# A change to a kernel

A Trainium2 kernel in raw Bass. Each change is traced through the code before it is run; then its result is given, and at the end why.

## The inputs

The reference program's inputs, by name, type and shape:

~~~text
L0_attn_hidden_states: float32 [4, 512, 512]
L0_attn_q_weight: float32 [512, 512]
L0_attn_q_scale: float32 [512]
L0_attn_k_weight: float32 [128, 512]
L0_attn_k_scale: float32 [128]
L0_attn_v_weight: float32 [128, 512]
L0_attn_v_scale: float32 [128]
L0_attn_o_weight: float32 [512, 512]
L0_attn_o_scale: float32 [512]
L0_ffn_w1: float32 [1792, 512]
L0_ffn_mean_w1: float32 [1792, 512]
L0_ffn_w2: float32 [512, 1792]
L0_ffn_mean_w2: float32 [512, 1792]
L0_ffn_w3: float32 [1792, 512]
L0_ffn_mean_w3: float32 [1792, 512]
~~~

## The kernel

This version passes the check below. Parts that the changes do not touch are left out, as marked.

~~~python
import numpy as np
import concourse.bass as bass
from concourse import mybir
from contextlib import ExitStack
FP32 = mybir.dt.float32
FP32R = mybir.dt.float32r
BF16 = mybir.dt.bfloat16
I32 = mybir.dt.int32
I8 = mybir.dt.int8
ALU = mybir.AluOpType
ACT = mybir.ActivationFunctionType
AX = mybir.AxisListType
P = 128
BATCH, SEQ, HID = 4, 512, 512
HEADS, KV_HEADS = 32, 8
HEAD_DIM = HID // HEADS
REP = HEADS // KV_HEADS
GROUPS = BATCH * KV_HEADS
INTER = 1792
KT = HID // P
TT = SEQ // P
NT = BATCH * TT
IT = INTER // P
QT, KTILE, VTILE, OT = 0, 4, 5, 6
WTILES = 10
# ... lines 26 to 30 left out
ROWS = 3 * HEAD_DIM
SHIFTED = ROWS + 2
HALF = 64
J_ORDER = (0, 2, 1, 3)
# ... lines 35 to 47 stand in the diff
def settle(eng):
    eng.nop(nofuse=True)
Y_RING = 2
RING = 4
class Chain:
    def __init__(self, eng, sem):
        self.eng, self.sem, self.base, self.k, self.saved = eng, sem, 0, 0, 0
    def link(self, ins):
        ins.then_inc(self.sem, 1)
        self.k += 1
        self.eng.wait_ge(self.sem, self.base + self.k)
# ... lines 59 to 64 left out
def decoder_layer(nc, x, q_w, q_s, k_w, k_s, v_w, v_s, o_w, o_s, w1, m1, w2, m2, w3, m3, out):
    ctx = ExitStack()
    def sem(name):
        return ctx.enter_context(nc.semaphore(name))
# ... lines 69 to 74 left out
    fac_dram = nc.dram_tensor("factors", [2, WTILES, P], FP32, kind="Internal").ap()
    u_dram = nc.dram_tensor("weighted_values", [BATCH, KT, 2 * REP, 2 * HEAD_DIM, SEQ], FP32, kind="Internal").ap()
    rec_dram = nc.dram_tensor("reciprocals", [BATCH, HEADS, SEQ], FP32, kind="Internal").ap()
    x1_dram = nc.dram_tensor("residual", [NT, P, HID], FP32, kind="Internal").ap()
# ... lines 79 to 83 left out
    signs_o = keep("signs_o", [P, KT, HID], FP32R)
    fac_row = keep("fac_row", [P, 2, KT, P])
# ... lines 86 to 88 left out
    mid = region(until_c)
    stage = [mid(f"stage{p}", [P, 3, HID]) for p in range(RING)]
    wn, mn = stage[0::2], stage[1::2]
    v_sb = mid("v_sb", [P, GROUPS, TT, HEAD_DIM])
    dacc = mid("dacc", [P, 3, HID])
# ... lines 94 to 100 stand in the diff
    with ExitStack() as scope:
        sb = region(scope)
        w_nat = sb("w_nat", [P, WTILES, HID])
        w_sgn = sb("w_sgn", [P, WTILES, HID], BF16)
    probs = [mid(f"probs{s}", [P, REP, SEQ]) for s in range(TT)]
    mid("below_late", [P, 1280])
    with ExitStack() as scope:
        sb = region(scope)
        xn = sb("xn", [P, TT, HID])
        signs = sb("signs_qkv", [P, KT, BIT_IN], FP32R)
        scl = sb("scl", [P, WTILES])
        wstat = sb("wstat", [P, 6, WTILES])
        stats = sb("stats", [P, NT, 6])
# ... lines 114 to 120 stand in the diff
        q_lo = [sb(f"q_lo{s}", [P, SEQ], FP32R) for s in range(Q_RING)]
        g_mask = [sb(f"g_mask{p}", [P, SEQ], I32) for p in range(2)]
        g_alt = [sb(f"g_alt{p}", [P, SEQ]) for p in range(2)]
# ... lines 124 to 132 left out
    fxh = late("fxh", [P, KT, SEQ], FP32R)
    fxl = late("fxl", [P, KT, SEQ], FP32R)
    an = late("an", [P, TT, HID])
    ah = late("ah", [P, KT, SEQ], FP32R)
    al = late("al", [P, KT, SEQ], FP32R)
    x1 = late("x1", [P, TT, HID])
    oy = late("oy", [P, SEQ])
    o_mask = late("o_mask", [P, SEQ], I32)
    o_alt = late("o_alt", [P, SEQ])
# ... lines 142 to 146 left out
    with ExitStack() as scope:
        sb = region(scope)
        sb("below_sgn", [P, 2144])
        sgn = sb("sgn", [P, IT, 3, HID], I8)
    with ExitStack() as scope:
        sb = region(scope)
# ... lines 153 to 156 left out
    psum = ctx.enter_context(nc.psum_tensor("psum", [P, 8, 512], FP32))
    BANK = [psum[:, i, :] for i in range(8)]
    x_in = sems("x_in", BATCH)
# ... lines 160 to 162 left out
    wstat_ok = sem("wstat_ok")
# ... lines 164 to 166 left out
    fac_out = sem("fac_out")
    fac_in = sem("fac_in")
    facc_init = sem("facc_init")
    stat_ch = sem("stat_ch")
    rstd_ok = sem("rstd_ok")
    dve_ch = sem("dve_ch")
    xn_ok = sem("xn_ok")
    xT_ok = sem("xT_ok")
    xe_ok = sem("xe_ok")
    xh_ok = sem("xh_ok")
    xl_ok = sem("xl_ok")
# ... lines 178 to 185 left out
    v_ok = sem("v_ok")
    slot_in = sems("slot_in", 4)
    slot_init = sem("slot_init")
    vs_ok = sem("vs_ok")
# ... lines 190 to 194 left out
    shift_in = sems("shift_in", 4)
    t_mm = sem("t_mm")
    exp_ok = sem("exp_ok")
    pv_mm = sem("pv_mm")
# ... lines 199 to 213 left out
    o_mm = sem("o_mm")
    oy_ok = sem("oy_ok")
# ... lines 216 to 226 left out
    coeff_ok = sem("coeff_ok")
# ... lines 228 to 245 left out
    WEIGHT_SETS = ((QT, 4), (KTILE, 2), (OT, 4))
    NI = len(ITEMS)
    LAST_G = GROUPS - 1
    GATE, UP, DOWN = 0, 1, 2
    NORM_STEP = KT + TT
    LAG = 4
    MT = KTILE + 2
# ... lines 253 to 267 stand in the diff
    SLOT_LOADS = 4 * 16
    STORES = 3 * 16
    def stored(b, i):
        return STORES * ((5 * b + i) // Q_RING + 1)
    def load_group(eng, g, s, done):
        for h in range(2):
            eng.dma_start(q_slot[s][HALF * h:HALF * h + ROWS].bitcast(FP32),
                          q_dram[g, 2 * h:2 * h + 2].rearrange("j r t -> r j t")).then_inc(done, 16)
            eng.dma_start(k_slot[s][HALF * h:HALF * h + ROWS].bitcast(FP32), k_dram[g]).then_inc(done, 16)
# ... lines 277 to 283 stand in the diff
            return "item", b, ITEM_AT.index(at)
        if at == VT_AT:
            return "vT", b
        return None
    ring_users = [("max", 0)]
    for g in range(GROUPS):
        for kt in range(TT):
            ring_users += [("score", g, kt, j) for j in J_ORDER[:3]]
            if kt == 1 and g < LAST_G:
# ... lines 293 to 296 left out
    ring_place = {user: n for n, user in enumerate(ring_users)}
    def ring_bank(user):
        return RING3[ring_place[user] % len(RING3)]
    def score_number(g, kt, j):
        return 16 * g + 4 * kt + J_ORDER.index(j)
    def ring_free(eng, user):
        n = ring_place[user] - len(RING3)
        if n < 0:
            return
        kind, *which = ring_users[n]
        if kind == "max":
            eng.wait_ge(sh_lo, which[0] + 1)
        elif kind == "score":
            eng.wait_ge(exp_ok, score_number(*which) + 1)
        elif kind == "xT":
# ... lines 312 to 317 stand in the diff
    def _(sp):
        def load_tokens(b):
            sp.dma_start(xn[:], x[b].rearrange("(t p) c -> p t c", p=P)).then_inc(x_in[b], 16)
        def store_item(b, i):
            c = 5 * b + i
            m = ITEMS[i]
            hi, lo = q_hi[c % Q_RING][:].bitcast(FP32), q_lo[c % Q_RING][:].bitcast(FP32)
            g = KV_HEADS * b + 2 * m
            def place(r):
                if i == 0:
                    return k_dram[KV_HEADS * b:KV_HEADS * (b + 1), r:r + HEAD_DIM, :]
                return q_dram[g:g + 2, :, r:r + HEAD_DIM, :].rearrange("g j d t -> (g j) d t")
            sp.wait_ge(qh_ok, c + 1)
            sp.dma_start(place((0, HEAD_DIM)[i == 0]), hi).then_inc(part_out[c % Q_RING], 16)
            sp.dma_start(place((HEAD_DIM, 2 * HEAD_DIM)[i == 0]), hi).then_inc(part_out[c % Q_RING], 16)
            sp.wait_ge(ql_ok, c + 1)
            sp.dma_start(place((2 * HEAD_DIM, 0)[i == 0]), lo).then_inc(part_out[c % Q_RING], 16)
        def group_stored(g):
            b, m = g // KV_HEADS, g % KV_HEADS // 2
            for i in (0, 1 + m):
                sp.wait_ge(part_out[(5 * b + i) % Q_RING], stored(b, i))
        load_tokens(0)
        sp.wait_ge(w_in[1], 32)
        sp.dma_start(w_nat[:, OT:, :], o_w.rearrange("(t p) c -> p t c", p=P)).then_inc(w_in[2], 16)
        sp.wait_ge(xT_ok, KT)
# ... lines 343 to 376 stand in the diff
            sp.dma_start(dst[:, 2, :].rearrange("p (t c) -> p t c", c=P),
                         sources[2][:, bass.ds(e * P, P)].rearrange("(t p) c -> p t c", p=P)).then_inc(done, 16)
        def load_sums(b):
            settle(sp)
            for k in range(KT):
                sp.dma_start(sums[2 * REP * TT * k:2 * REP * TT * (k + 1)],
                             u_dram[bass.ds(b, 1), k, :, HEAD_DIM, :].rearrange("o r (q t) -> (o r) q t", q=TT)
                             ).then_inc(sums_in, 16)
        def load_batch(b):
            sp.dma_start(x1[:], x[bass.ds(b, 1)].rearrange("o (t p) c -> (o p) t c", p=P)).then_inc(x_again, 16)
            for kt in range(KT):
                sp.dma_start(an[:, kt, :], u_dram[bass.ds(b, 1), kt].rearrange("o r c t -> (o r) c t")[:, 0:HEAD_DIM, :]
                             ).then_inc(an_in, 16)
        def load_reciprocals(b):
# ... lines 391 to 395 left out
            for kt in range(KT):
                heads = rec_dram[bass.ds(b, 1), 2 * REP * kt:2 * REP * (kt + 1), :].rearrange("o h t -> (o h) t")
                sp.dma_start(al[:, kt, :].bitcast(FP32), heads.unsqueeze(1).to_broadcast([2 * REP, HEAD_DIM, SEQ])
# ... lines 399 to 403 left out
            load_tile(e, wn[e % 2], (w1, w3, w2), fw_in[e % 2])
            load_tile(e, mn[e % 2], (m1, m3, m2), fw_in[e % 2])
        for e in range(2):
# ... lines 407 to 445 stand in the diff
        def store_residual(b):
            sp.wait_ge(x1_ok, 4 * (b + 1))
            settle(sp)
# ... lines 449 to 453 left out
        for p in range(2):
            sp.wait_ge(u_out[p], 16 * GROUPS // 2)
# ... lines 456 to 466 left out
        with sp.Fori(0, BATCH - 1) as b:
# ... lines 468 to 474 left out
            sp.wait_ge(o_mm, 4 * (b + 1))
# ... lines 476 to 483 left out
        sp.wait_ge(out_done, 64 * BATCH)
    @block.gpsimd
    def _(pool):
# ... lines 487 to 495 left out
        def token_factor(b):
            pool.wait_ge(stat_ch, 9 * (b + 1))
            c = slice(TT * b, TT * (b + 1))
            nc.gpsimd.tensor_tensor(rstd[:, c], ve[:, c], half[:, c], ALU.pow).then_inc(rstd_ok, 1)
        token_factor(0)
        pool.wait_ge(rstd_ok, 1)
        for s in range(4):
# ... lines 503 to 532 stand in the diff
            pool.wait_ge(yq_ok, n + 1)
            if i == 1:
                pool.wait_ge(vT_mm, b)
# ... lines 536 to 538 left out
            nc.gpsimd.tensor_scalar(mask, y, wstat[:, 4, m:m + 1], 0.0, ALU.mult, ALU.is_equal).then_inc(mask_ok, 1)
        def split_item(b, i):
# ... lines 541 to 546 left out
            nc.gpsimd.tensor_tensor(q_lo[c % Q_RING][:], g_alt[n % 2][:], q_hi[c % Q_RING][:].bitcast(FP32), ALU.subtract
                                    ).then_inc(ql_ok, 1)
        def difference(e):
            pool.wait_ge(fw_in[e % 2], 96 * (e // 2 + 1))
            nc.gpsimd.tensor_tensor(wn[e % 2][:], wn[e % 2][:], mn[e % 2][:], ALU.subtract).then_inc(fd_ok, 1)
        def add_magnitude(e):
            pool.wait_ge(fabs_ok, 3 * (e + 1))
            positive(pool, facc_ok, e)
# ... lines 555 to 568 stand in the diff
                    if at == ITEM_AT[i] + GUARD_LAG:
                        guard_item(b + 1, i)
                    if at == ITEM_AT[i] + PRED_LAG and i < 5:
# ... lines 572 to 577 left out
        for g in range(GROUPS):
# ... lines 579 to 601 left out
    def _(act):
# ... lines 603 to 608 left out
        for src, t0, tiles in ((q_s, QT, 4), (k_s, KTILE, 1), (v_s, VTILE, 1), (o_s, OT, 4)):
            act.dma_start(scl[:, t0:t0 + tiles], src.rearrange("(t p) -> p t", p=P),
                          allow_slow_non_contiguous=True).then_inc(scl_in, 16)
        def sign_tile(m):
            nc.scalar.activation(w_sgn[:, m, :], w_nat[:, m, :], ACT.Sign, scale=wstat[:, 2, m:m + 1]).then_inc(sgn_ok, 1)
        def signs_out(m):
# ... lines 615 to 617 left out
            nc.scalar.activation(dst, src, ACT.Copy).then_inc(signs_ok, 1)
        for n, (t0, tiles) in enumerate(WEIGHT_SETS[:2]):
            act.wait_ge(wstat_ok, n + 1)
# ... lines 621 to 624 left out
        act.wait_ge(wstat_ok, 4)
        def scale_item(b, i, bank):
# ... lines 627 to 629 left out
            nc.scalar.activation(yq[n % 2][:], BANK[bank], ACT.Copy, scale=wstat[:, 3, ITEMS[i]:ITEMS[i] + 1]).then_inc(yq_ok, 1)
        def hi_item(i):
# ... lines 632 to 634 left out
            nc.scalar.activation(q_hi[i % Q_RING][:], g_alt[i % 2][:], ACT.Copy).then_inc(qh_ok, 1)
        def values_out(b, bank):
            act.wait_ge(vT_mm, b + 1)
            nc.scalar.activation(v_sb[:, KV_HEADS * b:KV_HEADS * (b + 1), :, :],
                                 BANK[bank].rearrange("p (t h d) -> p h t d", t=TT, d=HEAD_DIM), ACT.Copy).then_inc(v_ok, 1)
        for kt in range(KT):
            act.wait_ge(xT_ok, kt + 1)
            nc.scalar.activation(xh[:, kt, :], BANK[kt], ACT.Copy).then_inc(xh_ok, 1)
# ... lines 643 to 647 left out
        act.wait_ge(wstat_ok, 3)
        for m in range(OT, WTILES):
            sign_tile(m)
        for m in range(OT, WTILES):
            signs_out(m)
        def beside_out(user):
            kind, b, *which = user
            bank = ring_bank(user)
# ... lines 656 to 669 stand in the diff
            positive(act, o_mm, 4 * b)
            nc.scalar.activation(ah[:, kt, :], an[:, kt, :], ACT.Copy).then_inc(ah_ok, 1)
        def hi_norm(b, kt):
            act.wait_ge(x2T_mm, 4 * b + kt + 1)
            positive(act, u_mm, IT * b)
            nc.scalar.activation(fxh[:, kt, :], BANK[norm_bank(b, kt)], ACT.Copy).then_inc(fxh_ok, 1)
        def act_slice(g, kt):
            for j in J_ORDER:
# ... lines 678 to 681 left out
                        beside_out(beside(g, kt))
                act.wait_ge(t_mm, score_number(g, kt, j) + 1)
                if j == 0:
# ... lines 685 to 693 stand in the diff
                    act.wait_ge(fd_ok, e + 1)
                    nc.scalar.activation(sgn[:, e, k, :], wn[e % 2][:, k, :], ACT.Sign).then_inc(fsgn_ok, 1)
                if 3 <= k < 6:
                    nc.scalar.activation(mn[e % 2][:, k - 3, :], wn[e % 2][:, k - 3, :], ACT.Abs).then_inc(fabs_ok, 1)
        def copy_u(g):
            act.wait_ge(pv_mm, 4 * g + 4)
            if g >= 2:
                act.wait_ge(u_out[g % 2], 16 * (g // 2))
            nc.scalar.activation(u_sb[g % 2][:], BANK[6], ACT.Copy).then_inc(u_ok, 1)
        for g in range(GROUPS):
            for kt in range(TT):
                act_slice(g, kt)
        copy_u(LAST_G)
        def weights_out(e):
            for k, dst in enumerate((w1T, w3T, w2T)):
                act.wait_ge(wT_mm, 3 * e + k + 1)
                nc.scalar.activation(dst[:, e, :], BANK[3 * (e % 2) + k], ACT.Copy).then_inc(wT_ok, 1)
        for p in range(2):
            act.wait_ge(u_out[p], 16 * GROUPS // 2)
# ... lines 713 to 719 left out
        def hi_gate_up(n, src, parity):
            if n is not None:
                act.wait_ge(u_mm, n - 1)
            for k, w in enumerate((w1T, w3T)):
                nc.scalar.activation(wh[parity][:, k, :], w[:, bass.ds(src, 1), :].rearrange("p o c -> p (o c)"),
                                     ACT.Copy).then_inc(wh_ok, 1)
        def act_tile(b, e, nxt, p):
# ... lines 727 to 729 left out
            nc.scalar.activation(gate[:], BANK[GATE], ACT.Silu).then_inc(silu_ok, 1)
            act.wait_ge(h_ok, CREDIT + n + 1)
            act.wait_ge(d_mm, CREDIT + n - 1)
            nc.scalar.activation(hh[p][:], gate[:], ACT.Copy).then_inc(hh_ok, 1)
# ... lines 734 to 751 left out
    def _(dve):
# ... lines 753 to 756 left out
        chain = Chain(dve, dve_ch)
        def token_stats(b, t):
            if t == 0:
                dve.wait_ge(x_in[b], 16)
            v.bn_stats(stats[:, TT * b + t, :], xn[:, t, :]).then_inc(stat_ch, 1)
        def token_means(b):
            dve.wait_ge(stat_ch, 9 * b + TT)
            for t in range(TT * b, TT * (b + 1)):
                v.bn_aggr(mv[:, t, :], stats[:, t, :]).then_inc(stat_ch, 1)
            dve.wait_ge(stat_ch, 9 * b + 2 * TT)
            c = slice(TT * b, TT * (b + 1))
            v.tensor_scalar(ve[:, c], mv[:, c, 1], EPS, None, ALU.add).then_inc(stat_ch, 1)
        def weight_scales(n):
# ... lines 770 to 774 left out
            v.reciprocal(wstat[:, 2, c], wstat[:, 1, c]).then_inc(wstat_ok, 1)
        def output_scales(c):
# ... lines 777 to 779 left out
            v.tensor_scalar(wstat[:, 3, c], wstat[:, 5, c], -FLT_MAX, FLT_MAX, ALU.max, ALU.min).then_inc(wstat_ok, 1)
# ... lines 781 to 785 left out
        dve.wait_ge(rstd_ok, 1)
        for t in range(TT):
            v.tensor_scalar(xn[:, t, :], xn[:, t, :], mv[:, t, 0:1], rstd[:, t:t + 1], ALU.subtract, ALU.mult).then_inc(xn_ok, 1)
# ... lines 789 to 792 left out
        dve.wait_ge(wstat_ok, 5)
        def select_item(b, i):
# ... lines 795 to 797 left out
            v.copy_predicated(g_alt[n % 2][:], g_mask[n % 2][:], yq[n % 2][:]).then_inc(yg_ok, 1)
        def guard(i):
# ... lines 800 to 804 left out
            v.tensor_scalar(mask, y, wstat[:, 4, m:m + 1], 0.0, ALU.mult, ALU.is_equal).then_inc(mask_ok, 1)
# ... lines 806 to 808 left out
        def lo_item(i):
            dve.wait_ge(qh_ok, i + 1)
            v.tensor_tensor(q_lo[i % Q_RING][:], g_alt[i % 2][:], q_hi[i % Q_RING][:].bitcast(FP32), ALU.subtract).then_inc(ql_ok, 1)
        for kt in range(KT):
            dve.wait_ge(xh_ok, kt + 1)
            v.tensor_tensor(xl[:, kt, :], BANK[kt], xh[:, kt, :].bitcast(FP32), ALU.subtract).then_inc(xl_ok, 1)
        for i in range(NI):
            guard(i)
        def maxima(nn):
            g, q, jj = nn // 8, nn % 8 // 2, nn % 2
            dve.wait_ge(s_mm, nn + 1)
            pair = psum[:, 2 * jj:2 * jj + 2, :]
            column = nmx[g % 2][:].rearrange("p (h j t) -> p h j t", h=2, j=2)[:, :, jj, q]
            v.tensor_reduce(column, pair, AX.X, ALU.max, negate=True).then_inc(s_max, 1)
# ... lines 823 to 829 stand in the diff
            v.scalar_tensor_tensor(shift[g % 2][:, 1, :], src, -SHIFT_MAX, shift[g % 2][:, 0, :].bitcast(FP32),
                                   ALU.max, ALU.subtract).then_inc(sh_lo, 1)
        def invert_sums(b):
            dve.wait_ge(sums_in, 64 * (b + 1))
            v.reciprocal(sums[:], sums[:]).then_inc(rec_ok, 1)
        def attended(b, kt):
            if kt == 0:
                dve.wait_ge(an_in, 128 * (b + 1))
            v.tensor_tensor(an[:, kt, :], an[:, kt, :], al[:, kt, :].bitcast(FP32), ALU.mult).then_inc(aT_ok, 1)
        def lo_attended(b, kt):
            dve.wait_ge(ah_ok, 4 * b + kt + 1)
            v.tensor_tensor(al[:, kt, :], an[:, kt, :], ah[:, kt, :].bitcast(FP32), ALU.subtract).then_inc(al_ok, 1)
        def lo_norm(b, kt):
# ... lines 843 to 865 stand in the diff
                last = v.bn_aggr(mv2[:, t, :], st2[:, t, :])
            chain.link(last)
            v.tensor_scalar(ve2[:], mv2[:, :, 1], EPS, None, ALU.add).then_inc(ve2_ok, 1)
            dve.wait_ge(rstd2_ok, b + 1)
            dve.wait_ge(al_ok, 4 * (b + 1))
            for t in range(TT):
                v.tensor_scalar(an[:, t, :], x1[:, t, :], mv2[:, t, 0:1], rstd2[:, t:t + 1],
# ... lines 873 to 882 stand in the diff
            b, at = g // KV_HEADS, 4 * (g % KV_HEADS) + kt
            n = 8 * g + 2 * kt + S_AHEAD
# ... lines 885 to 913 stand in the diff
                split_shift(0)
        for g in range(GROUPS):
            for kt in range(TT):
                dve_slice(g, kt)
        second_norm(0, c_chain)
        dve.wait_ge(coeff_ok, 1)
        dve.wait_ge(fsgn_ok, 3 * IT)
        for e in range(IT):
            slot = e % RING
            dve.wait_ge(m_in[slot], 48 * (e // RING + 1))
            for k in range(3):
                v.scalar_tensor_tensor(stage[slot][:, k, :], sgn[:, e, k, :], coeff[:, k:k + 1], stage[slot][:, k, :],
                                       ALU.mult, ALU.add).then_inc(w_ok, 1)
            if e in NORM_TILES:
                n = 2 * NORM_TILES.index(e)
                lo_norm(0, n)
                lo_norm(0, n + 1)
        def lo_gate_up(done, src, parity):
            for k, w in enumerate((w1T, w3T)):
                dve.wait_ge(wh_ok, done + k + 1)
                v.tensor_tensor(wl[parity][:, k, :], w[:, bass.ds(src, 1), :].rearrange("p o c -> p (o c)"),
                                wh[parity][:, k, :].bitcast(FP32), ALU.subtract).then_inc(wl_ok, 1)
        def dve_tile(b, e, src, nxt, p):
# ... lines 937 to 939 left out
            v.tensor_tensor(gate[:], gate[:], BANK[UP], ALU.mult).then_inc(h_ok, 1)
            dve.wait_ge(hh_ok, n + 1)
            v.tensor_tensor(hl[p][:], gate[:], hh[p][:].bitcast(FP32), ALU.subtract).then_inc(hl_ok, 1)
            dve.wait_ge(dh_ok, n + 1)
            v.tensor_tensor(dl[p][:], w2T[:, bass.ds(src, 1), :].rearrange("p o c -> p (o c)"),
                            dh[p][:].bitcast(FP32), ALU.subtract).then_inc(dl_ok, 1)
            if nxt is not None:
                lo_gate_up(2 * (n + 2), nxt, p)
        def results(b):
            dve.wait_ge(d_mm, CREDIT + IT * (b + 1))
            dve.wait_ge(res_in, 16 * (b + 1))
            for t in range(TT):
                v.tensor_tensor(res[:, t, :], BANK[DOWN + t], res[:, t, :], ALU.add).then_inc(res_ok, 1)
# ... lines 953 to 979 left out
    def _(pe):
        pe.nop(nofuse=True).then_inc(d_mm, CREDIT)
        mm, tr = nc.tensor.matmul, nc.tensor.transpose
        pe.wait_ge(const_ok, 5)
        def transpose_signs(m):
            pe.wait_ge(sgn_ok, m + 1)
            positive(pe, signs_ok, m - 3)
            for kt in range(KT):
                last = tr(BANK[m % 4].bitcast(BF16)[:, kt * P:(kt + 1) * P], w_sgn[:, m, kt * P:(kt + 1) * P], ident16[:])
            last.then_inc(sgnT_ok, 1)
        def transpose_tokens(b, kt, bank):
            for t in range(TT):
                last = tr(BANK[bank][:, t * P:(t + 1) * P], xn[:, t, kt * P:(kt + 1) * P], ident[:])
            last.then_inc(xT_ok, 1)
        def project_item(b, i, bank):
            m = ITEMS[i]
            w = slice(m * P, (m + 1) * P)
            for kt in range(KT):
                mm(BANK[bank], signs[:, kt, w], xh[:, kt, :], start=(kt == 0), stop=False)
                last = mm(BANK[bank], signs[:, kt, w], xl[:, kt, :], start=False, stop=(kt == KT - 1))
            last.then_inc(q_mm, 1)
        def transpose_values_in(b, bank):
            n = NI * (b + 1)
            pe.wait_ge(yg_ok, n)
            for t in range(TT):
                last = tr(BANK[bank][:, t * P:(t + 1) * P], g_alt[(n - 1) % 2][:, t * P:(t + 1) * P], ident[:])
            last.then_inc(vT_mm, 1)
        for m in range(OT):
            transpose_signs(m)
        pe.wait_ge(signs_ok, OT)
        pe.wait_ge(xn_ok, TT)
        for kt in range(KT):
            transpose_tokens(0, kt, kt)
        pe.wait_ge(xl_ok, KT)
        for i in range(NI):
            positive(pe, yq_ok, i - 2)
            project_item(0, i, 4 + i % 3)
        transpose_values_in(0, 7)
        for m in range(OT, WTILES):
            transpose_signs(m)
# ... lines 1020 to 1029 stand in the diff
                transpose_tokens(b, which[0], ring_bank(user))
            elif kind == "item":
                if which[0] == 0:
                    pe.wait_ge(xl_ok, KT * (b + 1))
                project_item(b, which[0], ring_bank(user))
            else:
                transpose_values_in(b, ring_bank(user))
        def scores(nn):
            g, q, jj = nn // 8, nn % 8 // 2, nn % 2
            s = g % 4
            if nn % 8 == 0:
                pe.wait_ge(slot_in[s], SLOT_LOADS * (g // 4 + 1))
            positive(pe, s_max, nn - 1)
            for h in (1, 0):
                rows = slice(HALF * h, HALF * h + ROWS)
                last = mm(BANK[2 * jj + h], q_slot[s][rows, jj, q * P:(q + 1) * P], k_slot[s][rows, :], start=True, stop=True)
            last.then_inc(s_mm, 1)
        def transpose_maxima(g):
            pe.wait_ge(s_max, 8 * g + 8)
            ring_free(pe, ("max", g))
            tr(BANK[ring_bank(("max", g))][0:REP * TT, 0:P], nmx[g % 2][:], ident[:]).then_inc(mT_ok, 1)
# ... lines 1051 to 1057 stand in the diff
            mm(BANK[ring_bank(("score", g, kt, j))], k_slot[s][rows, kt * P:(kt + 1) * P], q_slot[s][rows, jj, :],
               start=True, stop=True).then_inc(t_mm, 1)
        def weigh_values(g, kt):
            pe.wait_ge(exp_ok, 16 * g + 4 * kt + 4)
            if kt == 0:
# ... lines 1063 to 1080 stand in the diff
            if kt == 0:
                pe.wait_ge(xn2_ok, 4 * (b + 1))
                pe.wait_ge(oy_ok, 4 * (b + 1))
            if kt >= 2:
                if isinstance(b, int):
                    pe.wait_ge(fxl_ok, kt - 1)
                else:
                    pe.wait_ge((silu_ok, h_ok)[kt - 2], CREDIT + IT * b)
            for t in range(TT):
                last = tr(BANK[norm_bank(b, kt)][:, t * P:(t + 1) * P], an[:, t, kt * P:(kt + 1) * P], ident[:])
# ... lines 1091 to 1097 stand in the diff
                scores(n + 1)
            shifted_scores(g, kt, J_ORDER[1])
            shifted_scores(g, kt, J_ORDER[2])
            if kt > 0:
                weigh_values(g, kt - 1)
            elif g > 0:
                weigh_values(g - 1, TT - 1)
            if kt == 1 and g < LAST_G:
                transpose_maxima(g + 1)
# ... lines 1107 to 1119 stand in the diff
                transpose_maxima(0)
        for g in range(GROUPS):
            for kt in range(TT):
                pe_slice(g, kt)
        weigh_values(LAST_G, TT - 1)
        pe.wait_ge(u_ok, GROUPS)
        for e in range(IT):
            for k in range(3):
                pe.wait_ge(w_ok, 3 * e + k + 1)
                if e == 1 and k == 0:
                    pe.wait_ge(oy_ok, TT)
                if e >= 2:
                    pe.wait_ge(wT_ok, 3 * (e - 2) + k + 1)
                for t in range(TT):
                    last = tr(BANK[3 * (e % 2) + k][:, t * P:(t + 1) * P], stage[e % RING][:, k, t * P:(t + 1) * P], ident[:])
                last.then_inc(wT_mm, 1)
# ... lines 1136 to 1144 left out
        def gate_up(n, p, start=None):
            for k, (bank, used, done) in enumerate(((GATE, silu_ok, g_mm), (UP, h_ok, u_mm))):
                pe.wait_ge(wl_ok, 2 * n + k + 1)
                pe.wait_ge(used, CREDIT + n)
                for kt in range(KT):
                    c = slice(kt * P, (kt + 1) * P)
                    last = three(BANK[bank], wh[p][:, k, c], wl[p][:, k, c], fxh[:, kt, :], fxl[:, kt, :],
                                 kt == 0, kt == KT - 1)
                last.then_inc(done, 1)
        def down(n, p, first, final):
            pe.wait_ge(dl_ok, n + 1)
            pe.wait_ge(hl_ok, CREDIT + n + 1)
            for t in range(TT):
                c = slice(t * P, (t + 1) * P)
                last = three(BANK[DOWN + t], hh[p][:, c], hl[p][:, c], dh[p][:], dl[p][:], first, final)
            last.then_inc(d_mm, 1)
        with pe.Fori(0, BATCH - 1) as b:
            pe.wait_ge(fxl_ok, 4 * (b + 1))
            for e in range(IT):
                gate_up(IT * b + e, e % 2)
                if e == 1:
                    pe.wait_ge(res_ok, CREDIT + 4 * b)
# ... lines 1167 to 1173 stand in the diff
        n = IT * (BATCH - 1)
        pe.wait_ge(fxl_ok, 4 * BATCH)
        gate_up(n, 0)
        gate_up(n + 1, 1)
        pe.wait_ge(res_ok, CREDIT + 4 * (BATCH - 1))
# ... lines 1179 to 1183 left out
        down(IT * BATCH - 1, 1, False, True)
# ... lines 1185 to 1188 left out
_OUTS = [((BATCH, SEQ, HID), "float32")]
# ... lines 1190 to 1206 left out
~~~

## The check

Each version is built for the chip and then run in the instruction-level simulator with its race detector on. The run must end, and the outputs must be finite and agree with the reference within bounds. A version can fail by a data race, a semaphore race, a deadlock, NaN or inf, wrong values, a read of memory that it has not written, or a refusal by the build. The simulator fills memory that was never written with NaN and refuses most reads of bytes that still belong to an earlier tile.

## Change 1, to the kernel above

~~~diff
--- before.py
+++ after.py
@@ -35,13 +35,16 @@
 RING3 = (4, 5, 7)
 ITEMS = (KTILE, QT, QT + 1, QT + 2, QT + 3, VTILE)
 SLICES = KV_HEADS * TT
-STATS_AT, AGGR_AT, NORM_AT, XT_AT, SPLIT_AT = 0, 4, 5, 8, 9
-ITEM_AT = tuple(13 + 2 * i for i in range(len(ITEMS)))
-GUARD_LAG, PRED_LAG = 1, 4
-VT_AT = 28
+XT_AT, SPLIT_AT, STATS_AT, AGGR_AT = 0, 1, 12, 16
+NORM_AT = (24, 26, 28, 30)
+ITEM_AT = tuple(5 + 3 * i for i in range(len(ITEMS)))
+GUARD_LAG, PRED_LAG = 1, 3
+VT_AT = 24
+INVERT_AT, ATTENDED_AT, PROJECT_AT, PROJECT_EVERY = 4, 10, 16, 4
 DIFF_AT = tuple(range(1, 112, 8))
 SIGN_LAG, ABS_LAG, SUM_LAG = 2, 5, 8
 Q_RING = 3
+V_SLOTS = 3
 def positive(eng, sem, value):
     if not isinstance(value, int) or value > 0:
         eng.wait_ge(sem, value)
@@ -94,7 +97,7 @@
     yq = [mid(f"yq{s}", [P, SEQ]) for s in range(Y_RING)]
     q_slot = [mid(f"q_slot{s}", [P, 2, SEQ], FP32R) for s in range(4)]
     k_slot = [mid(f"k_slot{s}", [P, SEQ], FP32R) for s in range(4)]
-    v_slot = [mid(f"v_slot{s}", [P, TT, 32]) for s in range(2)]
+    v_slot = [mid(f"v_slot{s}", [P, TT, 32]) for s in range(V_SLOTS)]
     nmx = [mid(f"nmx{s}", [P, REP * TT]) for s in range(2)]
     shift = [mid(f"shift{s}", [REP * TT, 2, P], FP32R) for s in range(2)]
     u_sb = [mid(f"u_sb{s}", [P, SEQ]) for s in range(2)]
@@ -114,7 +117,6 @@
         mv = sb("mv", [P, NT, 2])
         ve = sb("ve", [P, NT])
         rstd = sb("rstd", [P, NT])
-        xT = [sb(f"xT{p}", [P, SEQ]) for p in range(2)]
         xh = sb("xh", [P, KT, SEQ], FP32R)
         xl = sb("xl", [P, KT, SEQ], FP32R)
         q_hi = [sb(f"q_hi{s}", [P, SEQ], FP32R) for s in range(Q_RING)]
@@ -253,15 +255,9 @@
     CREDIT = 4
     S_AHEAD = 14
     S_USES = GROUPS * 8
-    SUMS_STEP = (0, 3)
-    ATTENDED_STEP = (2, 0)
-    SPLIT_STEP = (2, 1)
-    MEANS_STEP = (2, 1)
-    PROJECT_STEPS = [(2, 2), (2, 3), (3, 0), (3, 1)]
+    TOTALS_SLICE, MEANS_SLICE, COEFF_SLICE = 119, 121, 122
     NORM_TILES = (1, 2)
     MEAN_BANK = 0
-    def att_bank(b, n):
-        return n if isinstance(b, int) else 6 + n % 2
     def norm_bank(b, n):
         return (6, 7, 6, 7)[n] if isinstance(b, int) else (6, 7, GATE, UP)[n]
     block = ctx.enter_context(nc.Block())
@@ -277,7 +273,8 @@
     def beside(g, kt):
         b, at = g // KV_HEADS + 1, 4 * (g % KV_HEADS) + kt
         if b == BATCH:
-            return None
+            t = (at - PROJECT_AT) // PROJECT_EVERY
+            return ("project", t) if at in range(PROJECT_AT, SLICES, PROJECT_EVERY) else None
         if XT_AT <= at < XT_AT + KT:
             return "xT", b, at - XT_AT
         if at in ITEM_AT:
@@ -312,6 +309,8 @@
             eng.wait_ge(xe_ok, 4 * (which[0] - 1) + which[1] + 1)
         elif kind == "item":
             eng.wait_ge(yq_ok, NI * which[0] + which[1] + 1)
+        elif kind == "project":
+            eng.wait_ge(oy_ok, which[0] + 1)
         else:
             eng.wait_ge(v_ok, which[0] + 1)
     @block.sync
@@ -343,34 +342,35 @@
         load_tokens(1)
         store_item(0, 0)
         store_item(0, 1)
-        sp.wait_ge(slot_init, 10)
+        sp.wait_ge(slot_init, 8 + V_SLOTS)
         for g in range(2):
             group_stored(g)
             load_group(sp, g, g, slot_in[g])
         store_item(0, 2)
-        store_item(0, 3)
-        store_item(0, 4)
-        group_stored(2)
-        load_group(sp, 2, 2, slot_in[2])
-        sp.wait_ge(wstat_ok, 5)
-        sp.dma_start(fac_dram.rearrange("a w p -> p a w"), wstat[:, 3:5, :],
-                     allow_slow_non_contiguous=True).then_inc(fac_out, 16)
-        sp.wait_ge(fac_out, 16)
-        sp.dma_start(fac_row[:].rearrange("p a t c -> p a (t c)"),
-                     fac_dram[:, OT:].rearrange("a w p -> a (w p)").unsqueeze(0).to_broadcast([P, 2, KT * P])
-                     ).then_inc(fac_in, 16)
+        def load_factors():
+            sp.wait_ge(wstat_ok, 5)
+            sp.dma_start(fac_dram.rearrange("a w p -> p a w"), wstat[:, 3:5, :],
+                         allow_slow_non_contiguous=True).then_inc(fac_out, 16)
+        def spread_factors():
+            sp.wait_ge(fac_out, 16)
+            sp.dma_start(fac_row[:].rearrange("p a t c -> p a (t c)"),
+                         fac_dram[:, OT:].rearrange("a w p -> a (w p)").unsqueeze(0).to_broadcast([P, 2, KT * P])
+                         ).then_inc(fac_in, 16)
         def load_shift(g, s):
             for part, ready in enumerate((sh_hi, sh_lo)):
+                r = ROWS + part
                 sp.wait_ge(ready, g + 1)
-                for h in range(2):
-                    r = HALF * h + ROWS + part
-                    sp.dma_start(q_slot[s][r:r + 1].bitcast(FP32).rearrange("o j (t c) -> o (j t) c", c=P),
-                                 shift[s % 2][8 * h:8 * h + 8, part, :].bitcast(FP32)).then_inc(shift_in[s], 16)
+                sp.dma_start(q_slot[s][r:P:HALF].bitcast(FP32).rearrange("h j (t c) -> h (j t) c", c=P),
+                             shift[s % 2][:, part, :].bitcast(FP32)).then_inc(shift_in[s], 16)
         def store_values(g, s):
             sp.wait_ge(u_ok, g + 1)
             sp.dma_start(u_dram.rearrange("b k r c t -> (b k r c) t")[bass.ds(P * g, P)], u_sb[s % 2][:]
                          ).then_inc(u_out[s % 2], 16)
         load_shift(0, 0)
+        group_stored(2)
+        load_group(sp, 2, 2, slot_in[2])
+        store_item(0, 3)
+        store_item(0, 4)
         def load_tile(e, dst, sources, done):
             for k in range(2):
                 sp.dma_start(dst[:, k, :], sources[k][bass.ds(e * P, P), :]).then_inc(done, 16)
@@ -407,39 +407,43 @@
             load_difference(e)
         def sp_group(g):
             b, at = divmod(4 * g, SLICES)
-            first, last = g == 0, g >= GROUPS - 4
             s = g % 4
-            if b + 1 < BATCH:
-                for i in range(5):
-                    if at <= ITEM_AT[i] + 6 < at + 4:
-                        store_item(b + 1, i)
+            if g < LAST_G:
+                load_shift(g + 1, (s + 1) % 4)
             if g + 3 < GROUPS:
                 positive(sp, t_mm, 16 * g)
                 group_stored(g + 3)
                 load_group(sp, g + 3, (s + 3) % 4, slot_in[(s + 3) % 4])
-            if g < LAST_G:
-                load_shift(g + 1, (s + 1) % 4)
+            if g > 0:
+                store_values(g - 1, s + 3)
+            if b + 1 < BATCH:
+                for i in range(5):
+                    if at <= ITEM_AT[i] + PRED_LAG + 3 < at + 4:
+                        store_item(b + 1, i)
+            if b + 2 < BATCH and at == XT_AT + 4:
+                sp.wait_ge(xl_ok, KT * (b + 2))
+                load_tokens(b + 2)
             for e in range(2, IT):
                 if 4 * g - 2 < DIFF_AT[e - 2] + SUM_LAG + 1 <= 4 * g + 2:
                     load_difference(e)
-            if b + 2 < BATCH and at == XT_AT + 4:
-                sp.wait_ge(xT_ok, KT * (b + 2))
-                load_tokens(b + 2)
-            if last and s == 0:
+            if g == 3:
+                load_factors()
+            if g == 5:
+                spread_factors()
+            if b == BATCH - 1 and at == 0:
                 for p in range(2):
                     sp.wait_ge(u_out[p], 16 * KV_HEADS // 2)
                 load_sums(0)
+                sp.wait_ge(v_ok, BATCH)
                 load_batch(0)
-            if last and s == 1:
+            if b == BATCH - 1 and at == 4:
                 load_reciprocals(0)
-            if last and s >= 2:
-                if s == 2:
+            if g >= GROUPS - 2:
+                if g == GROUPS - 2:
                     sp.wait_ge(facc_ok, IT)
                     sp.wait_ge(fsgn_ok, 3 * IT)
                 for e in range(2 * (s - 2), 2 * (s - 1)):
                     load_tile(e, stage[e], (m1, m3, m2), m_in[e])
-            if not first:
-                store_values(g - 1, s + 3)
         for g in range(GROUPS):
             sp_group(g)
         store_values(LAST_G, 3)
@@ -503,30 +507,34 @@
             for h in range(2):
                 nc.gpsimd.memset(k_slot[s][HALF * h + 32:HALF * h + HALF].bitcast(FP32), 1.0).then_inc(slot_init, 1)
         pool.wait_ge(slot_init, 8)
-        for s in range(2):
+        for s in range(V_SLOTS):
             nc.gpsimd.memset(v_slot[s][:, :, HEAD_DIM:], 1.0).then_inc(slot_init, 1)
         nc.gpsimd.memset(dacc[:], 0.0).then_inc(facc_init, 1)
         def fill_values(g):
-            nc.gpsimd.tensor_copy(v_slot[g % 2][:, :, 0:HEAD_DIM], v_sb[:, g, :, :]).then_inc(vs_ok, 1)
-        pool.wait_ge(slot_init, 10)
+            nc.gpsimd.tensor_copy(v_slot[g % V_SLOTS][:, :, 0:HEAD_DIM], v_sb[:, g, :, :]).then_inc(vs_ok, 1)
+        def norm_tokens(b, t):
+            n = TT * b + t
+            if t == 0:
+                token_factor(b)
+                pool.wait_ge(rstd_ok, b + 1)
+            nc.gpsimd.tensor_scalar(xn[:, t, :], xn[:, t, :], mv[:, n, 0:1], rstd[:, n:n + 1],
+                                    ALU.subtract, ALU.mult).then_inc(xn_ok, 1)
+        pool.wait_ge(slot_init, 8 + V_SLOTS)
         pool.wait_ge(facc_init, 1)
         pool.wait_ge(v_ok, 1)
         fill_values(0)
         fill_values(1)
-        def norm_tokens(b):
-            token_factor(b)
-            pool.wait_ge(rstd_ok, b + 1)
-            for t in range(TT):
-                n = TT * b + t
-                nc.gpsimd.tensor_scalar(xn[:, t, :], xn[:, t, :], mv[:, n, 0:1], rstd[:, n:n + 1],
-                                        ALU.subtract, ALU.mult).then_inc(xn_ok, 1)
+        for t in range(TT):
+            norm_tokens(1, t)
         def split_tokens(b, kt):
             pool.wait_ge(xe_ok, 4 * (b - 1) + kt + 1)
             if kt == 0:
                 pool.wait_ge(q_mm, NI * b)
-            nc.gpsimd.tensor_copy(xh[:, kt, :], xT[kt % 2][:]).then_inc(xh_ok, 1)
+            raw = xn[:, :, kt * P:(kt + 1) * P]
+            hi, lo = [part[:, kt, :].rearrange("p (t c) -> p t c", c=P) for part in (xh, xl)]
+            nc.gpsimd.tensor_copy(hi, raw).then_inc(xh_ok, 1)
             pool.wait_ge(xh_ok, 4 * b + kt + 1)
-            nc.gpsimd.tensor_tensor(xl[:, kt, :], xT[kt % 2][:], xh[:, kt, :].bitcast(FP32), ALU.subtract).then_inc(xl_ok, 1)
+            nc.gpsimd.tensor_tensor(lo, raw, hi.bitcast(FP32), ALU.subtract).then_inc(xl_ok, 1)
         def guard_item(b, i):
             n, m = NI * b + i, ITEMS[i]
             y, alt, mask = yq[n % 2][:], g_alt[n % 2][:], g_mask[n % 2][:]
@@ -555,14 +563,14 @@
             nc.gpsimd.tensor_tensor(dacc[:], dacc[:], mn[e % 2][:], ALU.add).then_inc(facc_ok, 1)
         def pool_slice(g, kt):
             b, at = g // KV_HEADS, 4 * (g % KV_HEADS) + kt
-            if kt == 1 and 0 < g < LAST_G:
-                pool.wait_ge(pv_mm, 4 * g)
-                if (g + 1) % KV_HEADS == 0:
-                    pool.wait_ge(v_ok, (g + 1) // KV_HEADS + 1)
-                fill_values(g + 1)
+            if kt == 2 and g + 2 < GROUPS:
+                positive(pool, pv_mm, 4 * g)
+                if (g + 2) % KV_HEADS == 0:
+                    pool.wait_ge(v_ok, (g + 2) // KV_HEADS + 1)
+                fill_values(g + 2)
+            if b + 2 < BATCH and at in NORM_AT:
+                norm_tokens(b + 2, NORM_AT.index(at))
             if b + 1 < BATCH:
-                if at == NORM_AT:
-                    norm_tokens(b + 1)
                 if SPLIT_AT <= at < SPLIT_AT + KT:
                     split_tokens(b + 1, at - SPLIT_AT)
                 for i in range(NI):
@@ -656,14 +664,11 @@
             if kind == "xT":
                 kt = which[0]
                 act.wait_ge(xT_ok, 4 * b + kt + 1)
-                if kt >= 2:
-                    act.wait_ge(xl_ok, 4 * b + kt - 1)
-                elif b > 1:
-                    act.wait_ge(xl_ok, 4 * b + kt - 1)
-                nc.scalar.activation(xT[kt % 2][:], BANK[bank], ACT.Copy).then_inc(xe_ok, 1)
+                nc.scalar.activation(xn[:, :, kt * P:(kt + 1) * P], BANK[bank].rearrange("p (t c) -> p t c", c=P),
+                                     ACT.Copy).then_inc(xe_ok, 1)
             elif kind == "item":
                 scale_item(b, which[0], bank)
-            else:
+            elif kind == "vT":
                 values_out(b, bank)
         def hi_attended(b, kt):
             act.wait_ge(aT_ok, 4 * b + kt + 1)
@@ -685,9 +690,9 @@
                     positive(act, pv_mm, 4 * g + kt - 3)
                 nc.scalar.activation(probs[kt][:, j, :], BANK[ring_bank(("score", g, kt, j))], ACT.Exp,
                                      scale=HEAD_DIM ** -0.5).then_inc(exp_ok, 1)
-            if g >= GROUPS - 4 and (g % 4, kt) == SPLIT_STEP:
-                for k in range(KT):
-                    hi_attended(0, k)
+            k = 4 * g + kt - SLICES * (BATCH - 1) - ATTENDED_AT - 1
+            if 0 <= k < KT:
+                hi_attended(0, k)
             for e in range(IT):
                 k = 4 * g + kt - DIFF_AT[e] - SIGN_LAG
                 if 0 <= k < 3:
@@ -823,7 +828,7 @@
         def split_shift(g):
             dve.wait_ge(mT_ok, g + 1)
             if g >= 2:
-                dve.wait_ge(shift_in[(g - 2) % 4], 64 * ((g - 2) // 4 + 1))
+                dve.wait_ge(shift_in[(g - 2) % 4], 32 * ((g - 2) // 4 + 1))
             src = BANK[ring_bank(("max", g))][0:REP * TT, 0:P]
             v.tensor_scalar(shift[g % 2][:, 0, :], src, -SHIFT_MAX, SHIFT_MAX, ALU.max, ALU.min).then_inc(sh_hi, 1)
             dve.wait_ge(sh_hi, g + 1)
@@ -843,23 +848,31 @@
             dve.wait_ge(fxh_ok, 4 * b + kt + 1)
             v.tensor_tensor(fxl[:, kt, :], BANK[norm_bank(b, kt)], fxh[:, kt, :].bitcast(FP32), ALU.subtract
                             ).then_inc(fxl_ok, 1)
-        def residual(b, t, chain):
-            row = [fac_row[:, a, :, :].rearrange("p t c -> p (t c)") for a in range(2)]
+        row = [fac_row[:, a, :, :].rearrange("p t c -> p (t c)") for a in range(2)]
+        def scale_output(b, t, bank):
+            if t == 0 and isinstance(b, int):
+                dve.wait_ge(fac_in, 16)
+            dve.wait_ge(o_mm, 4 * b + t + 1)
+            v.tensor_tensor(oy[:], BANK[bank], row[0], ALU.mult).then_inc(oy_ok, 1)
+            dve.wait_ge(oy_ok, 4 * b + t + 1)
+        def guard_output(chain):
             y = oy[:]
-            dve.wait_ge(o_mm, 4 * b + t + 1)
-            v.tensor_tensor(y, BANK[att_bank(b, t)], row[0], ALU.mult).then_inc(oy_ok, 1)
-            dve.wait_ge(oy_ok, 4 * b + t + 1)
             chain.link(v.tensor_tensor(o_alt[:], y, y, ALU.is_equal))
             chain.link(v.scalar_tensor_tensor(o_alt[:], o_alt[:], GUARD, y, ALU.mult, ALU.min))
             v.tensor_scalar(o_alt[:], o_alt[:], -GUARD, None, ALU.max)
             chain.link(v.scalar_tensor_tensor(o_mask[:], y, 0.0, row[1], ALU.mult, ALU.is_equal))
+        def add_output(b, t, chain):
             settle(dve)
-            chain.link(v.copy_predicated(o_alt[:], o_mask[:], y))
+            chain.link(v.copy_predicated(o_alt[:], o_mask[:], oy[:]))
             if t == 0:
                 dve.wait_ge(x_again, 16 * (b + 1))
             v.tensor_tensor(x1[:, t, :], x1[:, t, :], o_alt[:], ALU.add).then_inc(x1_ok, 1)
             dve.wait_ge(x1_ok, 4 * b + t + 1)
             chain.link(v.bn_stats(st2[:, t, :], x1[:, t, :]))
+        def residual(b, t, chain):
+            scale_output(b, t, 6 + t % 2)
+            guard_output(chain)
+            add_output(b, t, chain)
         def second_norm(b, chain):
             settle(dve)
             for t in range(TT):
@@ -873,10 +886,10 @@
                                 ALU.subtract, ALU.mult).then_inc(xn2_ok, 1)
         per_batch = TT * 5 + 1
         c_chain = Chain(dve, c_ch)
-        def weight_means():
-            dve.wait_ge(fac_in, 16)
+        def weight_totals():
             dve.wait_ge(facc_ok, IT)
             v.tensor_reduce(dtot[:], dacc[:], AX.X, ALU.add).then_inc(dtot_ok, 1)
+        def weight_means():
             dve.wait_ge(ctot_mm, 1)
             v.tensor_scalar(coeff[:], BANK[MEAN_BANK][:, 0:3], 1.0 / (INTER * HID), None, ALU.mult).then_inc(coeff_ok, 1)
         def dve_slice(g, kt):
@@ -885,29 +898,39 @@
             for a in range(2):
                 if n + a < S_USES:
                     maxima(n + a)
+                if a == 0 and b + 2 < BATCH:
+                    if STATS_AT <= at < STATS_AT + TT:
+                        token_stats(b + 2, at - STATS_AT)
+                    if at == AGGR_AT:
+                        token_means(b + 2)
                 if a == 0 and b + 1 < BATCH:
-                    if STATS_AT <= at < STATS_AT + TT:
-                        token_stats(b + 1, at - STATS_AT)
-                    if at == AGGR_AT:
-                        token_means(b + 1)
                     for i in range(NI):
                         if at == ITEM_AT[i] + PRED_LAG:
                             select_item(b + 1, i)
             if kt == 1 and g < LAST_G:
                 split_shift(g + 1)
-            step = (g % 4, kt) if g >= GROUPS - 4 else None
-            if step == SUMS_STEP:
-                invert_sums(0)
-            if step == MEANS_STEP:
+            if b == BATCH - 1:
+                if at == INVERT_AT:
+                    invert_sums(0)
+                if ATTENDED_AT <= at < ATTENDED_AT + KT:
+                    attended(0, at - ATTENDED_AT)
+                if ATTENDED_AT + 2 <= at < ATTENDED_AT + 2 + KT:
+                    lo_attended(0, at - ATTENDED_AT - 2)
+                if PROJECT_AT <= at:
+                    t, part = divmod(at - PROJECT_AT, PROJECT_EVERY)
+                    if part == 1:
+                        scale_output(0, t, ring_bank(("project", t)))
+                    if part == 2:
+                        guard_output(c_chain)
+                    if part == 3:
+                        add_output(0, t, c_chain)
+            if 4 * g + kt == TOTALS_SLICE:
+                weight_totals()
+            if 4 * g + kt == COEFF_SLICE:
                 weight_means()
-            if step == ATTENDED_STEP:
-                for k in range(KT):
-                    attended(0, k)
-            if step == SPLIT_STEP:
-                for k in range(KT):
-                    lo_attended(0, k)
-            if step in PROJECT_STEPS:
-                residual(0, PROJECT_STEPS.index(step), c_chain)
+        for i in range(TT):
+            token_stats(1, i)
+        token_means(1)
         for nn in range(S_AHEAD):
             maxima(nn)
             if nn == 8:
@@ -1020,10 +1043,13 @@
         pe.wait_ge(signs_ok, WTILES)
         pe.wait_ge(yq_ok, NI)
         pe.wait_ge(v_ok, 1)
-        pe.wait_ge(slot_init, 10)
+        pe.wait_ge(slot_init, 8 + V_SLOTS)
         def beside_in(user):
             kind, b, *which = user
             ring_free(pe, user)
+            if kind == "project":
+                project(0, b, ring_bank(user))
+                return
             if kind == "xT":
                 if which[0] == 0:
                     pe.wait_ge(xn_ok, TT * (b + 1))
@@ -1051,7 +1077,7 @@
         def shifted_scores(g, kt, j):
             s = g % 4
             if kt == 0 and j == 0:
-                pe.wait_ge(shift_in[s], 64 * (g // 4 + 1))
+                pe.wait_ge(shift_in[s], 32 * (g // 4 + 1))
             ring_free(pe, ("score", g, kt, j))
             h, jj = divmod(j, 2)
             rows = slice(HALF * h, HALF * h + SHIFTED)
@@ -1063,18 +1089,18 @@
                 pe.wait_ge(vs_ok, g + 1)
                 positive(pe, u_ok, g)
             for j in range(REP):
-                last = mm(psum[32 * j:32 * j + 32, 6, :], v_slot[g % 2][:, kt, :], probs[kt][:, j, :],
+                last = mm(psum[32 * j:32 * j + 32, 6, :], v_slot[g % V_SLOTS][:, kt, :], probs[kt][:, j, :],
                           start=(kt == 0), stop=(kt == TT - 1))
             last.then_inc(pv_mm, 1)
-        def project(b, t):
+        def project(b, t, bank):
             if t == 0:
                 pe.wait_ge(al_ok, 4 * (b + 1))
                 positive(pe, fxl_ok, 4 * b)
             if t >= 2 and not isinstance(b, int):
                 pe.wait_ge(oy_ok, 4 * b + t - 1)
             for kt in range(KT):
-                mm(BANK[att_bank(b, t)], ah[:, kt, t * P:(t + 1) * P], signs_o[:, kt, :], start=(kt == 0), stop=False)
-                last = mm(BANK[att_bank(b, t)], al[:, kt, t * P:(t + 1) * P], signs_o[:, kt, :],
+                mm(BANK[bank], ah[:, kt, t * P:(t + 1) * P], signs_o[:, kt, :], start=(kt == 0), stop=False)
+                last = mm(BANK[bank], al[:, kt, t * P:(t + 1) * P], signs_o[:, kt, :],
                           start=False, stop=(kt == KT - 1))
             last.then_inc(o_mm, 1)
         def transpose_norm(b, kt):
@@ -1091,7 +1117,6 @@
             last.then_inc(x2T_mm, 1)
         def pe_slice(g, kt):
             n = 8 * g + 2 * kt + S_AHEAD
-            step = (g % 4, kt) if g >= GROUPS - 4 else None
             shifted_scores(g, kt, J_ORDER[0])
             if n < S_USES:
                 scores(n)
@@ -1107,13 +1132,10 @@
             if beside(g, kt):
                 beside_in(beside(g, kt))
             shifted_scores(g, kt, J_ORDER[3])
-            if step == MEANS_STEP:
+            if 4 * g + kt == MEANS_SLICE:
                 pe.wait_ge(dtot_ok, 1)
                 pe.wait_ge(s_max, S_USES)
                 mm(BANK[MEAN_BANK][:, 0:3], ones[:], dtot[:], start=True, stop=True).then_inc(ctot_mm, 1)
-                pe.wait_ge(coeff_ok, 1)
-            if step in PROJECT_STEPS:
-                project(0, PROJECT_STEPS.index(step))
         for nn in range(S_AHEAD):
             scores(nn)
             if nn == 8:
@@ -1167,7 +1189,7 @@
                 if e > 0:
                     down(IT * b + e - 1, (e - 1) % 2, e == 1, False)
                 if LAG + KT <= e < LAG + KT + TT:
-                    project(b + 1, e - LAG - KT)
+                    project(b + 1, e - LAG - KT, 6 + (e - LAG - KT) % 2)
             for kt in range(KT):
                 transpose_norm(b + 1, kt)
             down(IT * (b + 1) - 1, 1, False, True)
~~~

### Trace

1. The diff, in order.
- Constants: `XT_AT`, `SPLIT_AT`, `STATS_AT`, `NORM_AT`, `ITEM_AT` move; `V_SLOTS = 3`; `xT` goes, so every later buffer of that scope lies 2 x 2048 = 4096 bytes nearer to the scope's start.
- `beside` and `ring_free` gain `project` users on banks 4, 5, 7.
- SP: factor loads move to g = 3 and 5; `load_shift` uses two DMAs; `sp_group` is reordered; `load_sums`/`load_batch` move from g = 28 to g = 24, and `load_reciprocals` to g = 25.
- Pool: fills run two groups ahead; `norm_tokens` is split; the split reads `xn`.
- ACT: transposed tokens go into `xn`; `hi_attended` is spread over slices.
- DVE: stats run two batches ahead; residual is cut in three; totals and means are separated; the shift wait is 32.
- PE: the shift wait is 32; `project` takes a bank; the mean matmul stays at slice 121.

2. Does the new `xn` reuse lose tokens? PE transposes `xn[:, t, kt*P:(kt+1)*P]` for all t, then raises `xT_ok`. ACT waits `4 * b + kt + 1` and writes exactly those columns. Pool waits `xe_ok`, copies to `xh`, then subtracts into `xl`. SP reloads only after `xl_ok` reaches `KT * (b + 2)`: for b = 0 that is 8, the end of batch 1. No column is overwritten early.

3. Are the stats ordered with the normalisation? Batch 1 stats run before `maxima(0)`, and Pool waits `stat_ch` 18 in `token_factor(1)`. Batch 2: load at g = 1, stats at slices 12 to 15, means at 16, norms at 24 to 30, transpose at slice 32, which waits `xn_ok` 12. Batch 3 repeats this at b = 1. At b = 2, `b + 2 < BATCH` is false in all three places. The counts agree.

4. Three value slots: at g = 0, kt = 2 group 2 goes to slot 2, last touched by its memset, which `slot_init` 11 covers. At g = 5, group 7 goes to slot 1, used by group 4, with `pv_mm` 20 = groups 0 to 4. At g = 29, group 31 reuses group 28's slot after `pv_mm` 116. `v_ok` 2 at g = 6 comes from ACT at slice 24, before Pool's slice 26. Closed.

5. The shift DMA: destination `r:P:HALF` names partitions 48 and 112, or 49 and 113, with 8 x 128 elements each; the source has 16 x 128. The order h, (j t) matches the old `8 * h` split. The partition step is in dim 0, as the Trainium skill's DMA page demands. Two DMAs give 32 per group, and both waits now say 32. Closed.

6. Can SP block for ever? `load_shift(g + 1)` needs DVE slice (g, 1), whose maxima reach 8g + 17, group g + 2, loaded by the previous `sp_group` or by the prologue for group 2. In the prologue `load_shift(0, 0)` needs only groups 0 and 1. Items (0, 3) and (0, 4) are stored later, before `group_stored(4)` at g = 1. Batch 1 item 4 goes out at 17 + 6 = 23, g = 5, before `group_stored(14)` at g = 11. No cycle here.

7. Projection: reciprocals follow `invert_sums` at slice 100; attended runs at 106 to 109, `ah` at 107 to 110, `al` at 108 to 111, and PE projects at 112. DVE frees the ring bank by `oy_ok`, which `ring_free` names. `oy` is rewritten for t + 1 only after the linked `copy_predicated`. Bank 0 at slice 121: all 256 scores were issued by slice 120, and PE waits `s_max` 256. Closed.

8. Which old readers can the earlier `late` writes meet? Before, `load_batch(0)` ran in `sp_group(28)` after `group_stored(31)`. Now it runs in `sp_group(24)`, whose latest is `group_stored(27)`: m = 1, items 0 and 2, c = 15 and 17. Item (3, 3), c = 18, is stored at 14 + 6 = 20 and item (3, 4), c = 19, at 23, both from `sp_group(21)`. They are first awaited by `group_stored(28)` at g = 25 and `group_stored(30)` at g = 27. The new `sp.wait_ge(v_ok, BATCH)` covers `signs`, `xh`, `xl` and `g_alt` through the item chain, but not the `part_out` counts of c = 18 and 19. `u_out` counts other stores.

9. Do the bytes overlap? The region helper and lines 124 to 132 are left out; `fxh` appears to start 2688 bytes below the start of the `xn` scope, which comes after `below_late`. If `BIT_IN` is the six projected tiles, 768, then `xn` takes 8192, `signs` 12288 and the small tiles about 920, so `xh` starts near 21400, `xl` near 29592, `q_hi` near 37784, `q_lo` near 43928 and ends near 50072. In `late`, five 8192-byte tiles (`fxh` to `al`) precede `x1`, which then covers 38272 to 46464. That lies over part of `q_hi` and over `q_lo[0]` and `q_lo[1]`, the sources of c = 18 and 19. `al`, 30080 to 38272, touches `q_hi[0]`; it is filled at g = 25, after `group_stored(28)` has awaited c = 18.

10. Does issuing from one queue order the x1 load behind those stores' reads? The Trainium skill's DMA page says nothing orders DMAs across the 16 engines, and the dependable order is the completion semaphore. The store reads `q_lo[1]` and a later DMA from SP writes `x1` over it with no wait on `part_out[1]` at 336 between them. By the waits on `part_out` alone this is an unordered write after read, DMA against DMA.

11. Does DVE's early `oy` write meet the same stores? At slice 113 DVE first runs `maxima(240)`, needing group 30's slots, loaded after `group_stored(30)`, which awaits c = 19. That one is closed; the DMA into `x1` is not closed by a wait on `part_out`.

12. Weighing: tokens, value slots, ring banks and counts close. The likely open place is `load_batch(0)` moved four groups earlier, away from the waits that retired the last projection stores. Its certainty depends on the hidden layout and on the detector not treating one queue as ordered. The data would probably still be right in time, so the forecast is a reported data race rather than wrong values.

Verdict before the run: it fails with a data race (chance of passing: 40 in 100).

### Result

The version deadlocked.

~~~text
DeadlockException: Deadlock detected!
simulate(): machine quiescent with 14 timeline(s) still parked — deadlock:
  Core 0: PE waits for DVE, DVE waits for PE.
  The program has branches, so an instruction said to be still to come may never run.
  Core 0: PE is stuck at I-7769 (Matmult, kernel.py:1084): oy_ok (Sem171) is 0 and must be >= 1. DVE I-4214 (TensorTensor, kernel.py:856) would add 1, but comes 4 instructions after I-4208, where DVE is stuck; 7 more instructions would add to it.
  Core 0: DVE is stuck at I-4208 (EventSemaphore, just before kernel.py:833): mT_ok (Sem143) is 29 and must be >= 30. PE I-7781 (Matmult, kernel.py:1076) would add 1, but comes 8 instructions after I-7769, where PE is stuck; 2 more instruct
~~~

## Trying a fix

PE stands at line 1084, the score matmul, on `oy_ok` 1; DVE stands before line 833 on `mT_ok` 30, the wait of `split_shift(29)` in `dve_slice(28, 1)`. `beside` puts `("project", 0)` in slice (28, 0), likely just ahead of that slice's fourth score. Three ring users later comes the second score of (28, 1), which needs `oy_ok` 1 and precedes `transpose_maxima(29)`. DVE calls `split_shift(29)` before the new `part == 1` call of `scale_output`, closing the cycle; g = 29 and 30 repeat it. The scaling must precede the split. It fits after both `maxima`, whose scores PE issues before the blocked one; moving the projection would shift the ring. Steps 8 to 10 name a possible separate hazard of the earlier `load_batch(0)`: if nothing else orders those stores, it needs waits for items 3 and 4 of batch 3. The message's last sentence is cut.

~~~diff
--- before.py
+++ after.py
@@ -436,4 +436,6 @@
                 load_sums(0)
                 sp.wait_ge(v_ok, BATCH)
+                for i in (3, 4):
+                    sp.wait_ge(part_out[(5 * b + i) % Q_RING], stored(b, i))
                 load_batch(0)
             if b == BATCH - 1 and at == 4:
@@ -908,4 +910,7 @@
                         if at == ITEM_AT[i] + PRED_LAG:
                             select_item(b + 1, i)
+            if b == BATCH - 1 and at in range(PROJECT_AT + 1, SLICES, PROJECT_EVERY):
+                t = (at - PROJECT_AT) // PROJECT_EVERY
+                scale_output(0, t, ring_bank(("project", t)))
             if kt == 1 and g < LAST_G:
                 split_shift(g + 1)
@@ -919,6 +924,4 @@
                 if PROJECT_AT <= at:
                     t, part = divmod(at - PROJECT_AT, PROJECT_EVERY)
-                    if part == 1:
-                        scale_output(0, t, ring_bank(("project", t)))
                     if part == 2:
                         guard_output(c_chain)
~~~

At slice 113 DVE now needs only `o_mm` 1, which PE raises in slice 112, and then frees the ring bank before asking for `mT_ok` 30. Slices 117 and 121 follow the same order, and 125 has no split. Both added store waits ask for 336, seven stored items each, all issued by `sp_group(21)`. The remaining risk is a race in the hidden overlay, or a fault in the last groups, which the deadlock kept from running. Chance of passing: 72 in 100.

The patched version passed the check.

The run confirms that the scaling ahead of the split cures the deadlock; the patched version was not run on a chip. "DVE now needs only `o_mm` 1" is false: at t = 0 `dve.wait_ge(fac_in, 16)` comes too. "It needs waits" guesses at left-out layout, and that nothing else orders those stores.

## Why change 1 failed

The rule follows from the code's queues: a wait must not stand, on its own engine, ahead of an increment that the wait's producer needs first. Before the change the projections used `att_bank`, banks 0 to 3 for batch 0, outside `RING3`, so no score waited on `oy_ok`. The hangs page of the Trainium skill names unsatisfiable waits as a cause of hangs, so a chip would hang too (not run).

The trace in hindsight. Step 7 went wrong in its closing "Closed." Its sentence "DVE frees the ring bank by `oy_ok`, which `ring_free` names" is true, but it shows only that the release exists, not where it stands in `dve_slice` and what PE reaches first in `pe_slice`.

Step 6 sought cycles only through SP. Step 11 stepped through slice 113, named `maxima(240)`, and skipped `split_shift(29)`. Step 12 repeated the error of step 7 when it said that ring banks close.

Steps 8 to 10 forecast a race of `load_batch(0)` with the stores of c = 18 and 19. Their counts recompute, but the overlap rests on an estimated layout. Within one ring a later packet's write does come after an earlier packet's read, so the race of step 10 also needs packets of the two DMAs that meet on the same bytes from different rings. The failing run reported a deadlock and not this race, and the patched version waits for both stores, so its pass does not show whether the race was real.

To carry over. When a new user joins a rotating bank ring, find the user one full turn later and check that, on the releasing engine, nothing ahead of the release waits, directly or through another engine, for that user or for something that comes after it on its engine.
